# A change to a kernel

A Trainium2 kernel in raw Bass for eight cores. Each change is traced through the code before it is run; then its result is given, and at the end why.

## The inputs

From the reference program:

~~~python
kernel_name = 'mk_sandwich_d1_jaxref_r8_0d72cb'
_drawn_inputs = setup_inputs
def setup_inputs(seed: int=0):
    np.random.seed(seed)
    _w = jnp.asarray
    def _L0_attn_setup():
        import jax, jax.numpy as jnp
        import numpy as np
        HEADS = 16
        DIM_HEAD = 64
        key = jax.random.key(seed)
        ks = jax.random.split(key, 5)
        b, n, dim = (4, 256, 128)
        return {'x': jax.random.normal(ks[0], (b, n, dim), dtype=jnp.float32), 'Wq': jax.random.normal(ks[1], (dim, HEADS * DIM_HEAD), dtype=jnp.float32) * dim ** (-0.5), 'Wkv': jax.random.normal(ks[2], (dim, DIM_HEAD), dtype=jnp.float32) * dim ** (-0.5), 'null_kv': jax.random.normal(ks[3], (DIM_HEAD,), dtype=jnp.float32), 'Wout': jax.random.normal(ks[4], (HEADS * DIM_HEAD, dim), dtype=jnp.float32) * (HEADS * DIM_HEAD) ** (-0.5)}
    _L0_attn_in = _L0_attn_setup()
    def _L0_ffn_setup():
        import jax, jax.numpy as jnp
        import numpy as np
        DIM = 128
        HIDDEN = 512
        E = 8
        K = 2
        def _ffn_hidden(h, multiple_of=32):
            h = int(2 * h / 3)
            return multiple_of * ((h + multiple_of - 1) // multiple_of)
        EXP_HID = _ffn_hidden(HIDDEN)
        SH_HID = _ffn_hidden(HIDDEN // 2)
        def _swiglu(t, a, b, c):
            return jax.nn.silu(t @ a) * (t @ c) @ b
        key = jax.random.key(seed)
        ks = jax.random.split(key, 8)
        def xavier(k, shape, fan_in, fan_out):
            lim = np.sqrt(6.0 / (fan_in + fan_out)).astype(np.float32)
            return jax.random.uniform(k, shape, jnp.float32, -lim, lim)
        return {'x': jax.random.normal(ks[0], (2, 256, DIM), jnp.float32), 'gate_w': xavier(ks[1], (E, DIM), DIM, E), 'w1': xavier(ks[2], (E, DIM, EXP_HID), DIM, EXP_HID), 'w2': xavier(ks[3], (E, EXP_HID, DIM), EXP_HID, DIM), 'w3': xavier(ks[4], (E, DIM, EXP_HID), DIM, EXP_HID), 'sw1': xavier(ks[5], (DIM, SH_HID), DIM, SH_HID), 'sw2': xavier(ks[6], (SH_HID, DIM), SH_HID, DIM), 'sw3': xavier(ks[7], (DIM, SH_HID), DIM, SH_HID)}
    _L0_ffn_in = _L0_ffn_setup()
    _d = {'L0_attn_x': _L0_attn_in['x'], 'L0_attn_Wq': _L0_attn_in['Wq'], 'L0_attn_Wkv': _L0_attn_in['Wkv'], 'L0_attn_null_kv': _L0_attn_in['null_kv'], 'L0_attn_Wout': _L0_attn_in['Wout'], 'L0_ffn_gate_w': _L0_ffn_in['gate_w'], 'L0_ffn_w1': _L0_ffn_in['w1'], 'L0_ffn_w2': _L0_ffn_in['w2'], 'L0_ffn_w3': _L0_ffn_in['w3'], 'L0_ffn_sw1': _L0_ffn_in['sw1'], 'L0_ffn_sw2': _L0_ffn_in['sw2'], 'L0_ffn_sw3': _L0_ffn_in['sw3']}
    _x0 = _d['L0_attn_x']
    _d['L0_attn_x'] = jax.random.normal(jax.random.fold_in(jax.random.key(seed), 1), (2, 1024, 128), dtype=_x0.dtype)
    del _x0
    return _d
def setup_inputs(seed=0):
    import zlib
    import numpy as np
    out = dict(_drawn_inputs(seed))
    spreads = {}
    factors = {}
    for name, (base, spread) in spreads.items():
        noise = np.random.default_rng([zlib.crc32(name.encode()), seed]).standard_normal(out[name].shape)
        drawn = base * np.exp(spread * noise) if base else spread * noise
        out[name] = jnp.asarray(drawn.astype(out[name].dtype))
    for name, factor in factors.items():
        out[name] = (out[name] * factor).astype(out[name].dtype)
    return out
~~~

## The kernel

This version passes the check below. Parts that the changes do not touch are left out, as marked.

~~~python
from contextlib import ExitStack
import numpy as np
import concourse.bass as bass
from concourse import mybir
F32 = mybir.dt.float32
F32R = mybir.dt.float32r
BF16 = mybir.dt.bfloat16
ALU = mybir.AluOpType
ACT = mybir.ActivationFunctionType
AX_X = mybir.AxisListType.X
CORES = 8
P = 128
CH = 512
EPS = 1e-5
MASKED = -1.0e38
LOWEST = -3.0e38
def pieces_of_hidden(experts, hid, shared_hid):
    shared = [(c, min(P, shared_hid - c), None) for c in range(0, shared_hid, P)]
    pieces = shared[:1]
    owners = []
    for c in range(0, experts * hid, P):
        owner = (c // hid, (c + P - 1) // hid)
        if owner[0] != owner[1] or owner not in owners:
            owners.append(owner)
        pieces.append((shared_hid + c, P, len(owners) - 1))
    return pieces + shared[1:]
def wide_parts(p, dh, experts, tiles, heads, group):
    def spans(sizes):
        ends = np.cumsum(sizes)
        return [(int(e) - n, int(e)) for e, n in zip(ends, sizes)]
    return spans([p, 2 * dh, experts, 1, tiles]), spans([p, heads * (group + 2), p + 2, heads])
def gate_patterns(experts, hid):
    patterns = []
    for c in range(0, experts * hid, P):
        owner = (c + np.arange(P)) // hid
        if owner[0] != owner[-1] or not patterns or patterns[-1][-1] != owner[0] or patterns[-1][0] != owner[0]:
            patterns.append(owner)
    return patterns
def sandwich_layer(nc, x_own, x_keys, wq, wide_f, wide_b, wout, w_up, sw2, w2, select, out):
    TOK, D = x_own.shape
    N = x_keys.shape[0]
    DH = 64
    HEADS = wq.shape[1] // DH
    QH = 4
    QUADS = HEADS // QH
    PAIRS = HEADS // 2
    KB = N // P
    STRIDE = N // TOK
    TB = TOK // P
    GQ = P // QH
    E = select.shape[0] - 32
    UNITS_UP = w_up.shape[2]
    SHID = sw2.shape[0]
    HID = w2.shape[0] // E
    K_SCALE = float(DH) ** -0.5
    assert D == P and DH == 64 and N == 2 * CH and TB == 2 and GQ * KB == TOK and KB == 8
    PIECES = pieces_of_hidden(E, HID, SHID)
    NPC = len(PIECES)
    SHARED = [i for i, (_, _, gate) in enumerate(PIECES) if gate is None]
    gated = {i: n for n, i in enumerate(i for i in range(NPC) if i not in SHARED)}
    GATES = select.shape[1]
    COLS = QH * TOK
    HALF = COLS // 2
    first_of = [max(0, GQ * kb - 2) for kb in range(KB)]
    ORDER = [[0], [4, 7], [6, 5], [3], [2], [1]]
    BLOCKED = [[(0, 0), (1, 0)], [(2, 0), (3, 0), (4, 0)], [(0, 1), (1, 1)], [(2, 1), (3, 1)], [(4, 1), (5, 1)],
# ... lines 67 to 73 left out
    S, SPQ = len(steps), len(ORDER)
    NPB = 3
    LQ = SPQ * (QUADS - 1)
    BLOCK_STEPS = sum(parts[0][1] == 0 for parts in BLOCKED)
    def total(parts):
        return sum(QH * (t1 - t0) for _, t0, t1 in parts)
    def others(s):
        return [part for part in steps[s][1] if part[0]]
    def has_fix(s):
        return any(kb == KB - 1 for kb, _, _ in steps[s][1])
# ... lines 84 to 92 left out
        seen = P * (g + 1) + 2
# ... lines 94 to 99 left out
    U = len(units)
    SLOTS = 1 + max(u[3] for u in units)
    MB = 3
    FIRST_FILL = {1: ["max"] * 3, 2: ["max"] * 5, 3: ["max"] * 5, 4: ["max"] * 1, 5: ["mt", "q"]}
    WARM = (12, 3, 1, 8, 3, 1)
    FILL = {0: ["max"] * 3, 1: ["max"] * 4, 2: ["max"] * 4, 3: ["max"] * 3, 4: ["mt", "den"], 5: ["q"]}
# ... lines 106 to 123 left out
    HALF_UNITS, TURN_AT = sum(u[0] < KB // 2 for u in units), 7
# ... lines 125 to 131 left out
    KEYS_AT_A_TIME = ((0, KB // 4), (KB // 4, KB // 2), (KB // 2, KB))
    NORM_ENGINE = ["dve", "dve", "act", "dve"] * 2
    NORM_NO = [NORM_ENGINE[:t + 1].count(engine) for t, engine in enumerate(NORM_ENGINE)]
    NCHUNK = 8
    CW = UNITS_UP // NCHUNK
    assert CW * NCHUNK == UNITS_UP
    with ExitStack() as ctx:
        def sb(name, shape, dt=F32):
            return ctx.enter_context(nc.sbuf_tensor(name, shape, dt))
        def sem(name):
            return ctx.enter_context(nc.semaphore(name))
# ... lines 143 to 157 left out
        keys_both = sb("keys_both", [P, 2, N + 2], F32R)
        k_hi, k_lo = keys_both[:, 0, :], keys_both[:, 1, :]
        v_sb, v_fix = sb("v_sb", [P, KB, DH]), sb("v_fix", [1, DH])
        q_split = sb("q_split", [P, 2, COLS], F32R)
        q_hi = sb("q_hi", [P, 2, COLS], F32R)
        probs = sb("probs", [P, NPB, 2, HALF])
        probs_fix = sb("probs_fix", [1, 2, QH])
# ... lines 165 to 183 left out
        NRAW = 4
# ... lines 185 to 190 left out
        BEHIND = min(NPC - 1, early_pieces.shape[1] - NPC)
        assert BEHIND + keys_pieces.shape[1] >= NPC and all(rows == P for _, rows, _ in PIECES[:-1])
        def down_low_part(i0, i1):
            return early_pieces[:, NPC + i0:NPC + i1, :] if i1 <= BEHIND else keys_pieces[:, i0 - BEHIND:i1 - BEHIND, :]
        NH, NHS = NPB * COLS // TOK, 2 * COLS // TOK
        hidden_hi, hidden_lo = [part[:].rearrange("p q (c n) -> p (q c) n", n=TOK) for part in (q_hi, q_split)]
        down_sb = sb("down_sb", [P, TOK])
        silu_sb, hidden = sb("silu_sb", [P, 3, TOK]), probs[:].rearrange("p s r (c n) -> p (s r c) n", n=TOK)
        result = sb("result", [P, TB, D])
        scores = ctx.enter_context(nc.psum_tensor("scores", [P, 2, 2, CH], F32))
        o_ps = ctx.enter_context(nc.psum_tensor("o_ps", [P, CH], F32))
        misc = ctx.enter_context(nc.psum_tensor("misc", [P, MB, CH], F32))
# ... lines 203 to 206 left out
        down_loaded = sem("down_loaded")
        up_loaded = [sem(f"up_loaded{c}") for c in range(NCHUNK)]
        vec = sem("vec")
        var_ready, sqrt_done, norm_done = sem("var_ready"), sem("sqrt_done"), sem("norm_done")
        rstd_ready, shift_ready, norm_act = sem("rstd_ready"), sem("shift_ready"), sem("norm_act")
        wout_centered, squared = sem("wout_centered"), sem("squared")
        x1_ready, x1_done = sem("x1_ready"), sem("x1_done")
        eps_ready, tables_set = sem("eps_ready"), sem("tables_set")
        turned, t_high, t_low = sem("turned"), sem("t_high"), sem("t_low")
        consts_ready, weights_high, weights_low = sem("consts_ready"), sem("weights_high"), sem("weights_low")
        kv_filled, kv_high, kv_copied, kv_low = sem("kv_filled"), sem("kv_high"), sem("kv_copied"), sem("kv_low")
        v_turned, v_copied = sem("v_turned"), sem("v_copied")
        minus_ready, q_left = sem("minus_ready"), sem("q_left")
        q_filled, q_high, q_copied, q_low = sem("q_filled"), sem("q_high"), sem("q_copied"), sem("q_low")
        unit_filled, unit_max, m_ready = sem("unit_filled"), sem("unit_max"), sem("m_ready")
        mt_filled, rows_ready = sem("mt_filled"), sem("rows_ready")
        scores_ready, probs_ready, fix_ready = sem("scores_ready"), sem("probs_ready"), sem("fix_ready")
        av_done, o_copied, summed, sums_ready = sem("av_done"), sem("o_copied"), sem("summed"), sem("sums_ready")
        den_filled, den_turned, inv_small, inv_wide = (sem("den_filled"), sem("den_turned"), sem("inv_small"),
                                                       sem("inv_wide"))
        inv_ready, o_done, proj_filled = sem("inv_ready"), sem("o_done"), sem("proj_filled")
        up_high, up_low = sem("up_high"), sem("up_low")
        logits_filled, logits_shifted, exp_done = sem("logits_filled"), sem("logits_shifted"), sem("exp_done")
        comb_ready, comb_turned, comb_high, comb_low = (sem("comb_ready"), sem("comb_turned"), sem("comb_high"),
                                                        sem("comb_low"))
        wide_filled, wide_copied = sem("wide_filled"), sem("wide_copied")
        down_high, down_low, hidden_high, hidden_low = (sem("down_high"), sem("down_low"), sem("hidden_high"),
                                                        sem("hidden_low"))
        down_copied, end_turned = sem("down_copied"), sem("end_turned")
        up_filled, silu_done, hidden_ready, scaled, down_done = (sem("up_filled"), sem("silu_done"),
                                                                 sem("hidden_ready"), sem("scaled"), sem("down_done"))
        result_ready, stored = sem("result_ready"), sem("stored")
        block = ctx.enter_context(nc.Block())
        KV_BANKS, V_BANKS = (scores[:, 1, 1, :], o_ps[:]), (o_ps[:], scores[0:1, 1, 1, 0:DH])
        O_LAST, DEN_LAST = [misc[:, use_no[kind, QUADS - 1, i] % MB, :] for kind, i in (("o", 1), ("den", 0))]
        O_BANKS = (o_ps[:], O_LAST)
        PROJ_BANKS = (misc[:, use_no["proj", QUADS - 1, 0] % MB, :], o_ps[:])
        TURN_BANKS = [scores[:, 1, t, 0:P] for t in range(TB)]
        LOGIT_BANK, WIDE_BANKS = DEN_LAST, (PROJ_BANKS[0], O_LAST)
        DOWN_BANK = o_ps[:, 0:TOK]
        END_BANKS = (DEN_LAST[:, 0:D], PROJ_BANKS[0][:, 0:D])
        def step_cols(s):
            return scores[:, s % 2, :, :].rearrange("p b n -> p (b n)")
        def query_bank(q):
            return misc[:, use_no["q", q, 0] % MB, :] if q else scores[:, 1, 0, :]
        def queries_of(part, q, odd):
            return part[:, q % 2, :].rearrange("p (t r a) -> p r a t", r=2, a=QH // 2)[:, odd]
        def own_tokens(part):
            return part.rearrange("p (k n) -> p k n", k=KB)[:, :, 0:GQ]
        def up_bank(i):
            bank = O_LAST
            if i != UP_BANKS:
                n = i - (i > UP_BANKS)
                bank = scores[:, n // 2 % 2, n % 2, :]
            return bank.rearrange("p (m n) -> p m n", m=2)
        def chunk(c):
            return slice(c * CW, (c + 1) * CW)
        HIGH_AT = {1: (0, 1), 3: (2,), 4: (3,), 7: (4,), 9: (5,), 13: (6,), 15: (7,)}
        LOW_ON_POOL = {3: 2, 5: 3, 8: 4, 10: 5}
        LOW_FIRST = 2
        COPY_AT = 2
        UP_BANKS, WIDEN_AT = 4, 6
        FIRST_AT = (8, 9, 12)
        LAG = 10
        SPLIT_LAG, SPLIT_END, CLOSING = 7, 3, 6
# ... lines 272 to 275 left out
        DOWN_CUT = [(0, BEHIND), (BEHIND, 2 * BEHIND), (2 * BEHIND, NPC - 1), (NPC - 1, NPC)]
        DOWN_AT = {LQ - 5: (0,), LQ - 3: (1,), LQ - 1: (2, 3)}
        QW = QH * DH
        def chunks_for(i):
            c0, rows, _ = PIECES[i]
            return (c0 + rows - 1) // CW + 1
        def tiles_of(engine, tiles=range(KB)):
            return [t for t in tiles if NORM_ENGINE[t] == engine]
        def add_up(eng, s):
            q, parts = steps[s]
            eng.wait_ge(probs_ready, s + 1)
            eng.wait_ge(av_done, (s if parts[0][0] == 0 else SPQ * q) + 1)
            off, n = 0, sums_after[s] - len(others(s))
            for kb, t0, t1 in others(s):
                w = QH // 2 * (t1 - t0)
                eng.wait_ge(summed, n) if n else None
                acc = psums[:, q % 2, :, QH // 2 * t0:QH // 2 * t1]
                eng.tensor_tensor(acc, acc, probs[:, step_no[s] % NPB, :, off:off + w], ALU.add).then_inc(summed, 1)
                off, n = off + w, n + 1
# ... lines 295 to 313 left out
                                 ).then_inc(down_loaded, 16)
                if c >= NRAW:
                    sp.wait_ge(up_low, c - NRAW + 1)
                sp.dma_start(wu_raw[:, c % NRAW, :, :], w_up[:, :, chunk(c)]).then_inc(up_loaded[c], 16)
            for t in range(TB):
                sp.wait_ge(result_ready, t + 1)
                sp.dma_start(out[t * P:(t + 1) * P, :], result[:, t, :]).then_inc(stored, 16)
            sp.wait_ge(stored, 16 * TB)
        DOWN_LOADS = 16 * (len(SHARED) + 1)
        @block.gpsimd
        def _(pool):
            pool.memset(key_scale[:], K_SCALE)
            pool.memset(eps_sb[:], EPS).then_inc(eps_ready, 1)
            pool.memset(m_all[:], 0.0)
            pool.memset(m_part[:], LOWEST).then_inc(consts_ready, 1)
            def low(n, low_part, raw, high):
                pool.wait_ge(weights_high, n)
                pool.tensor_tensor(low_part, raw, high.bitcast(F32), ALU.subtract).then_inc(weights_low, 1)
            def low_experts(c):
                pool.wait_ge(up_high, c + 1)
                pool.tensor_tensor(wu_lo[:, :, chunk(c)], wu_raw[:, c % NRAW, :, :],
                                   wu_hi[:, :, chunk(c)].bitcast(F32), ALU.subtract).then_inc(up_low, 1)
            low(1, wkv_lo[:], wkv_raw, wkv_hi[:])
            low(2, wq_lo[:, 0:QW], wq_raw[:, 0:QW], wq_hi[:, 0:QW])
            low(3, wq_lo[:, QW:], wq_raw[:, QW:], wq_hi[:, QW:])
            for h in range(2):
                pool.wait_ge(kv_high, 2 + h)
                pool.wait_ge(kv_copied, 2 + h)
                keys = slice(1 + h * CH if h else 0, 1 + (h + 1) * CH)
                pool.tensor_tensor(k_lo[0:DH, keys], kf[:, keys], k_hi[0:DH, keys].bitcast(F32), ALU.subtract
                                   ).then_inc(kv_low, 1)
            low(4, gate_lo[:], gate_raw, gate_hi[:])
            for c in range(LOW_FIRST):
                low_experts(c)
            for s in range(LQ):
                q = s // SPQ
                if others(s):
                    add_up(pool, s)
                if s % SPQ == SPQ - 1:
                    pool.wait_ge(summed, sums_after[s])
                    pool.wait_ge(fix_ready, q + 1)
                    last = psums[0:1, q % 2, :, HALF - QH // 2:HALF]
                    pool.tensor_tensor(last, last, probs_fix[:, q % 2, :].rearrange("p (r a) -> p r a", r=2), ALU.add
                                       ).then_inc(sums_ready, 1)
                if s in LOW_ON_POOL:
# ... lines 359 to 361 left out
            for s in range(LQ, LQ + BLOCK_STEPS):
                add_up(pool, s)
            low_experts(NCHUNK - 1)
            pool.wait_ge(scores_ready, S)
            for n, (i0, i1) in enumerate(DOWN_CUT):
                rows = PIECES[i0][1]
                pool.wait_ge(down_high, n + 1)
                pool.tensor_tensor(down_low_part(i0, i1)[0:rows], down_w[0:rows, i0:i1, :],
                                   down_hi[0:rows, i0:i1, :].bitcast(F32), ALU.subtract).then_inc(down_low, 1)
            pool.wait_ge(x1_ready, TB)
            pool.tensor_tensor(x1[:], x1_rest[:], x_mean[:].broadcast_to([P, TB, D]), ALU.add).then_inc(x1_done, 1)
            for i, (_, rows, gate) in enumerate(PIECES):
                if gate is None:
                    continue
                pool.wait_ge(hidden_ready, i + 1)
                pool.wait_ge(wide_copied, gate // 2 + 1)
                pool.tensor_tensor(hidden[0:rows, i % NH, :], hidden[0:rows, i % NH, :], comb_wide[0:rows, gate, :],
                                   ALU.mult).then_inc(scaled, 1)
        @block.scalar
        def _(act):
            def deviations(n, first, tiles):
                act.wait_ge(var_ready, n)
                act.activation(std[:, first:first + tiles], mv[:, first:first + tiles, 1], ACT.Sqrt, bias=eps_sb[:]
                               ).then_inc(sqrt_done, 1)
            def sum_squares(n, src):
                act.activation(squares[:], src, ACT.Square, accum_out=square_sum[:, n:n + 1]).then_inc(squared, 1)
                act.wait_ge(squared, n + 1)
            def square_roots(n, end):
                act.activation(std[:, n:end], square_sum[:, n:end], ACT.Sqrt, bias=eps_sb[:], scale=1.0 / D
                               ).then_inc(sqrt_done, 1)
            def load_table(n, func):
                act.activation(scratch[:, n:n + 1], eps_sb[0:1, :], func).then_inc(tables_set, 1)
            def high_tokens(n, dst, bank):
                act.wait_ge(turned, n)
                act.activation(dst, bank, ACT.Copy).then_inc(t_high, 1)
            def high_queries(q):
                bank = query_bank(q).rearrange("p (a n) -> p a n", a=2)
                act.wait_ge(q_filled, q + 1)
                for odd in range(2 if q else 1):
                    act.activation(queries_of(q_split, q, odd)[0:DH], bank[odd * DH:(odd + 1) * DH, :, :], ACT.Copy
                                   ).then_inc(q_high, 1)
            def copy_queries(q, cols=slice(0, COLS)):
                act.wait_ge(q_high, 2 * (q + 1))
                act.activation(q_hi[0:DH, q % 2, cols], q_split[0:DH, q % 2, cols].bitcast(F32), ACT.Copy
                               ).then_inc(q_copied, 1)
            def high_experts(c):
                act.wait_ge(up_loaded[c], 16)
                act.activation(wu_hi[:, :, chunk(c)], wu_raw[:, c % NRAW, :, :], ACT.Copy).then_inc(up_high, 1)
            def high_down(n):
                if n == 0:
                    act.wait_ge(down_loaded, DOWN_LOADS)
                    act.wait_ge(q_filled, QUADS)
                i0, i1 = DOWN_CUT[n]
                rows = PIECES[i0][1]
                act.activation(down_hi[0:rows, i0:i1, :], down_w[0:rows, i0:i1, :], ACT.Copy).then_inc(down_high, 1)
            def take_heads(q, src, dst):
                if q >= 2:
                    act.wait_ge(o_done, q - 1)
                act.activation(dst, src, ACT.Copy).then_inc(o_copied, 1)
            def take_block(t):
                half = slice(t * HALF // 2, (t + 1) * HALF // 2)
                act.wait_ge(av_done, LQ + BLOCK_STEPS if t == 0 else S)
                take_heads(QUADS - 1, O_BANKS[t][:, half], o_sb[:, (QUADS - 1) % 2, half])
            act.wait_ge(eps_ready, 1)
            load_table(0, ACT.Sqrt)
# ... lines 427 to 445 left out
            def high_keys(h):
                act.wait_ge(kv_filled, h + 1)
                act.activation(k_hi[:, 1 + h * CH:1 + (h + 1) * CH], KV_BANKS[h], ACT.Copy, scale=K_SCALE
                               ).then_inc(kv_high, 1)
# ... lines 450 to 467 left out
            for s, (q, parts) in enumerate(steps):
                pos = s % SPQ
                act.wait_ge(scores_ready, s + 1)
                def exponential(dst, c0, c1):
                    src = step_cols(s)[:, c0:c1].rearrange("p (t r a) -> p r t a", r=2, a=QH // 2)
                    return act.activation(dst.rearrange("p r (t a) -> p r t a", a=QH // 2), src, ACT.Exp)
                first = 0
                if parts[0][0] == 0:
                    _, t0, t1 = parts[0]
                    if q >= 2 and t0 == 0:
                        act.wait_ge(den_filled, q - 1)
                    first = QH * (t1 - t0)
                    done = exponential(psums[:, q % 2, :, QH // 2 * t0:QH // 2 * t1], 0, first)
                if others(s):
                    if step_no[s] >= NPB:
                        old = slot_step[step_no[s] - NPB]
                        act.wait_ge(av_done, old + 1)
                        act.wait_ge(summed, sums_after[old])
                    done = exponential(probs[:, step_no[s] % NPB, :, 0:(total(parts) - first) // 2], first,
                                       total(parts))
                done.then_inc(probs_ready, 1)
                if has_fix(s):
                    act.activation(probs_fix[:, q % 2, :], step_cols(s)[0:1, total(parts):total(parts) + QH], ACT.Exp
                                   ).then_inc(fix_ready, 1)
                if pos == 0 and q:
                    act.wait_ge(av_done, s)
                    take_heads(q - 1, o_ps[:], o_sb[:, (q - 1) % 2, :])
                if s == LQ + BLOCK_STEPS:
                    take_block(0)
                for kind, of, _ in fill_of(q).get(pos, []):
                    if kind == "q":
                        high_queries(of)
                if pos == COPY_AT and q < QUADS - 1:
                    copy_queries(q + 1)
                for c in HIGH_AT.get(s, ()):
# ... lines 503 to 522 left out
            def silu(i):
                rows = PIECES[i][1]
                act.wait_ge(up_filled, i + 1)
                if i >= 3:
                    act.wait_ge(hidden_ready, i - 2)
                act.activation(silu_sb[0:rows, i % 3, :], up_bank(i)[0:rows, 0, :], ACT.Silu).then_inc(silu_done, 1)
            def high_hidden(i):
                rows, gate = PIECES[i][1:]
                if gate is None:
                    act.wait_ge(hidden_ready, i + 1)
                else:
                    act.wait_ge(scaled, gated[i] + 1)
                if i >= NHS:
                    act.wait_ge(down_done, i - NHS + 1)
                act.activation(hidden_hi[0:rows, i % NHS, :], hidden[0:rows, i % NH, :], ACT.Copy
                               ).then_inc(hidden_high, 1)
# ... lines 539 to 562 left out
        def _(pe):
            def take(use):
                n = use_no[use]
                if n >= MB:
# ... lines 567 to 571 left out
                    elif kind == "mt":
                        pe.wait_ge(rows_ready, 2 * q + i + 1)
                    else:
                        pe.wait_ge(den_turned, q + 1)
                return misc[:, n % MB, :]
            def queries(q):
                bank = take(("q", q, 0)) if q else query_bank(0)
                for weights, tokens in ((wq_hi, xk_hi), (wq_lo, xk_hi), (wq_hi, xk_lo)):
                    if q == 0:
                        pe.wait_ge(t_high if tokens is xk_hi else t_low, 2)
                    for j in range(2):
                        mm = pe.matmul(bank[:, j * TOK:(j + 1) * TOK], weights[:, (2 * q + j) * P:(2 * q + j + 1) * P],
                                       own_tokens(tokens), start=j == 0 and weights is wq_hi and tokens is xk_hi,
                                       stop=tokens is xk_lo, skip_group_check=True)
                mm.then_inc(q_filled, 1)
            def maximum_unit(q, i):
# ... lines 588 to 595 left out
                if masked:
                    mm = pe.matmul(bank[:, n - P - 2:n], identb, maskn, start=False, stop=True,
                                   skip_group_check=True)
                mm.then_inc(unit_filled, 1)
            def turn_maxima(q, half=1):
                pe.wait_ge(m_ready, q + half + 1)
                bank = take(("mt", q, half))
                pe.matmul(bank[DH:DH + KB, 0:P], m_all[:], ident, start=True, stop=True).then_inc(mt_filled, 1)
            def denominators(q):
                pe.wait_ge(sums_ready, q + 1)
                bank = take(("den", q, 0))
                for h in range(2):
                    mm = pe.matmul(bank[h * DH:(h + 1) * DH, :], key_scale[:], psums[:, q % 2, h, :], start=True,
                                   stop=True, skip_group_check=True)
                mm.then_inc(den_filled, 1)
            def score(s):
                q, parts = steps[s]
                par = q % 2
                if s % SPQ == 0:
                    pe.wait_ge(q_low, 2 * (q + 1))
                if s >= 2:
                    pe.wait_ge(probs_ready, s - 1)
                    if has_fix(s - 2):
                        pe.wait_ge(fix_ready, steps[s - 2][0] + 1)
                at, made = 0, []
                for kb, t0, t1 in parts:
                    first = GQ * kb - 2
                    masked = QH * max(0, GQ * (kb + 1) - t0)
                    mask = maskt[:, QH * (t0 - first):] if masked else None
                    end, col = at + QH * (t1 - t0), QH * t0
                    while at < end:
                        n = min(end, (at // CH + 1) * CH) - at
                        made.append((kb, step_cols(s)[:, at:at + n], slice(col, col + n), mask, min(masked, n)))
                        at, col, masked = at + n, col + n, 0
                def high(kb, dst, cols, mask, masked):
                    pe.matmul(dst, k_hi[:, kb * P:(kb + 1) * P], q_split[:, par, cols], start=True, stop=False)
                def low(kb, dst, cols, mask, masked):
                    mm = pe.matmul(dst, k_lo[0:DH + KB, kb * P:(kb + 1) * P], q_hi[0:DH + KB, par, cols], start=False,
                                   stop=True)
                    if masked:
                        mm = pe.matmul(dst[:, 0:masked], identb, mask[:, 0:masked], start=False, stop=True,
                                       skip_group_check=True)
                    return mm
                second = any(t1 > P for _, _, t1 in parts)
                if s % SPQ == 0 or s in (BLOCK_STEPS, LQ + BLOCK_STEPS):
                    for part in made:
                        high(*part)
                    if q == 0:
                        pe.wait_ge(kv_low, 2)
                    pe.wait_ge(q_copied, q + (2 if q or second else 1))
                    for kb, dst, cols, mask, masked in made:
                        pe.wait_ge(rows_ready, 2 * q + (2 if cols.stop > COLS // 2 else 1))
                        mm = low(kb, dst, cols, mask, masked)
                else:
                    if s % SPQ == 1:
                        pe.wait_ge(rows_ready, 2 * q + (2 if second else 1))
                    for part in made:
                        high(*part)
                        mm = low(*part)
                if has_fix(s):
                    dst, last = step_cols(s)[0:1, at:at + QH], slice(COLS - QH, COLS)
                    pe.matmul(dst, k_hi[:, N:N + 1], q_split[:, par, last], start=True, stop=False)
                    pe.matmul(dst, k_lo[0:DH + KB, N:N + 1], q_hi[0:DH + KB, par, last], start=False, stop=True)
                    mm = pe.matmul(dst, identb[0:1, 0:1], maskf[0:1, :], start=False, stop=True, skip_group_check=True)
                mm.then_inc(scores_ready, 1)
            def weigh(s):
                q, parts = steps[s]
                pe.wait_ge(probs_ready, s + 1)
                if s % SPQ == 0 and q:
                    pe.wait_ge(o_copied, q)
                bank = o_ps[:]
                if s >= LQ + BLOCK_STEPS:
                    bank = take(("o", q, 1)) if s == LQ + BLOCK_STEPS else O_LAST
                off = 0
                for kb, t0, t1 in parts:
                    w, dst = QH // 2 * (t1 - t0), slice(QH // 2 * t0, QH // 2 * t1)
                    for odd in range(2):
                        src = (probs[:, step_no[s] % NPB, odd, off:off + w] if kb else psums[:, q % 2, odd, dst])
                        mm = pe.matmul(bank[odd * DH:(odd + 1) * DH, dst], v_sb[:, kb, :], src, start=kb == 0,
                                       stop=False, skip_group_check=True)
                    off += w if kb else 0
                if has_fix(s):
                    pe.wait_ge(fix_ready, q + 1)
                    for odd in range(2):
                        mm = pe.matmul(bank[odd * DH:(odd + 1) * DH, HALF - QH // 2:HALF], v_fix[:],
                                       probs_fix[:, q % 2, odd * QH // 2:(odd + 1) * QH // 2], start=False,
                                       stop=False, skip_group_check=True)
                mm.then_inc(av_done, 1)
            def denominators_of_block(t):
                q, half = QUADS - 1, slice(t * HALF // 2, (t + 1) * HALF // 2)
                pe.wait_ge(summed, sums_after[LQ + BLOCK_STEPS - 1 if t == 0 else S - 1])
                if t == 0:
                    take(("den", q, 0))
                else:
                    pe.wait_ge(den_turned, QUADS)
                for odd in range(2):
                    mm = pe.matmul(DEN_LAST[odd * DH:(odd + 1) * DH, half], key_scale[:], psums[:, q % 2, odd, half],
                                   start=True, stop=t == 0, skip_group_check=True)
                return mm
            def denominators_of_last_step():
                q, off = QUADS - 1, 0
                for kb, t0, t1 in others(S - 1):
                    w = QH // 2 * (t1 - t0)
                    for odd in range(2):
                        pe.matmul(DEN_LAST[odd * DH:(odd + 1) * DH, QH // 2 * t0:QH // 2 * t1], key_scale[:],
                                  probs[:, step_no[S - 1] % NPB, odd, off:off + w], start=False, stop=True,
                                  skip_group_check=True)
                    off += w
                for odd in range(2):
                    mm = pe.matmul(DEN_LAST[odd * DH:(odd + 1) * DH, HALF - QH // 2:HALF], key_scale[0:1, :],
                                   probs_fix[:, q % 2, odd * QH // 2:(odd + 1) * QH // 2], start=False, stop=True,
                                   skip_group_check=True)
                return mm
            def project(t, pairs, done=False):
                for p in pairs:
                    mm = pe.matmul(PROJ_BANKS[t][:, 0:D], heads_out[:, p, t * P:(t + 1) * P], wout_sb[:, p, :],
                                   start=p == 0, stop=p == PAIRS - 1)
                if done:
                    mm.then_inc(proj_filled, 1)
            def keep_warm(n, bank):
                some = key_scale[:].bitcast(BF16)
                for _ in range(n):
                    pe.matmul(bank.rearrange("p (j n) -> p j n", j=CH // P), some,
                              some.unsqueeze(1).broadcast_to([P, CH // P, P]), start=True, stop=True,
                              skip_group_check=True)
# ... lines 721 to 723 left out
            for t in range(KB):
                pe.wait_ge(norm_act if NORM_ENGINE[t] == "act" else norm_done, NORM_NO[t])
                mm = pe.transpose(scores[:, 0, t * P // CH, t * P % CH:t * P % CH + P], xn[:, t, :], ident)
                if (t + 1) * P % CH == 0:
                    mm.then_inc(turned, 1)
            def keys_of(h, weights, tokens, first=False, last=False):
                return pe.matmul(KV_BANKS[h], weights[:], tokens[:, h * CH:(h + 1) * CH], start=first, stop=last)
            pe.wait_ge(weights_low, 2)
            pe.wait_ge(consts_ready, 2)
# ... lines 733 to 737 left out
            pe.wait_ge(t_low, 1)
            keys_of(0, wkv_hi, xk_lo, last=True).then_inc(kv_filled, 1)
            queries(0)
            keys_of(1, wkv_hi, xk_lo, last=True).then_inc(kv_filled, 1)
            keep_warm(WARM[1], misc[:, MB - 1, :])
            for i in range(U):
                maximum_unit(0, i)
                if i == 2:
                    pe.wait_ge(minus_ready, 1)
                    for odd in range(2):
                        mm = pe.matmul(query_bank(0).rearrange("p (a n) -> p a n", a=2),
                                       minus_ident[:, (1 - odd) * DH:(1 - odd) * DH + P],
                                       queries_of(q_split, 0, odd)[0:DH], start=False, stop=True, skip_group_check=True)
                    mm.then_inc(q_left, 1)
                if i == HALF_UNITS:
                    pe.wait_ge(kv_copied, 3)
                    pe.transpose(V_BANKS[1], kf[:, N:N + 1], ident[0:DH, 0:DH])
                    for kb in range(KB):
                        mm = pe.transpose(V_BANKS[0][:, kb * DH:(kb + 1) * DH], kf[:, kb * P:(kb + 1) * P],
                                          ident[0:DH, 0:DH])
                    mm.then_inc(v_turned, 1)
# ... lines 759 to 773 left out
            def make(q, pos, part):
                for kind, of, i in fill_of(q).get(pos, [])[part]:
                    if kind == "q":
                        queries(of)
                    elif kind == "max":
                        maximum_unit(of, i)
                    elif kind == "mt":
                        turn_maxima(of)
                    else:
                        denominators(of)
# ... lines 784 to 811 left out
            def logits_of(t, parts):
                for tokens, gate in parts:
                    mm = pe.matmul(LOGIT_BANK[:, t * E:(t + 1) * E], tokens[:, t * P:(t + 1) * P], gate[:],
                                   start=t == 0 and tokens is xo_hi and gate is gate_hi, stop=tokens is xo_lo,
                                   skip_group_check=True)
                return mm
# ... lines 818 to 831 left out
            def up(i):
# ... lines 833 to 838 left out
                for weights, tokens in ((wu_hi, xo_hi), (wu_lo, xo_hi), (wu_hi, xo_lo)):
                    if i == 0 and tokens is xo_lo:
                        logits_of(1, ((xo_hi, gate_hi), (xo_hi, gate_lo)))
                        pe.wait_ge(t_low, 4)
                        logits_of(1, ((xo_lo, gate_hi),)).then_inc(logits_filled, 1)
                    for m in range(2):
                        mm = pe.matmul(up_bank(i)[0:rows, m, :], weights[:, m, c0:c0 + rows], tokens[:],
                                       start=m == 0 and weights is wu_hi and tokens is xo_hi, stop=tokens is xo_lo,
                                       skip_group_check=True)
                mm.then_inc(up_filled, 1)
            def down(i):
                rows = PIECES[i][1]
                parts = ((down_hi[:, i, :], hidden_hi, hidden_high),
                         (down_low_part(i, i + 1)[:, 0, :], hidden_hi, hidden_high),
                         (down_hi[:, i, :], hidden_lo, hidden_low))
                for n, (weights, units_part, ready) in enumerate(parts):
                    pe.wait_ge(ready, i + 1)
                    mm = pe.matmul(DOWN_BANK, weights[0:rows], units_part[0:rows, i % NHS, :],
                                   start=i == 0 and n == 0, stop=i == NPC - 1 and n == len(parts) - 1)
                mm.then_inc(down_done, 1)
            def spread_gate():
                pe.wait_ge(comb_ready, 1)
                for t in range(TB):
                    mm = pe.transpose(WIDE_BANKS[0][0:E, t * P:(t + 1) * P], comb[:, t, :], ident)
                mm.then_inc(comb_turned, 1)
            def widen(k):
                pe.wait_ge(comb_low, 1)
                pe.wait_ge(sel_ready, 1)
                if k >= 2:
                    pe.wait_ge(wide_copied, k - 1)
                elif k == 1:
                    pe.wait_ge(hidden_ready, UP_BANKS + 1)
                for j in range(2):
                    mm = pe.matmul(WIDE_BANKS[k % 2][:, j * TOK:(j + 1) * TOK], sel[:, 2 * k + j, :], comb_t[:],
                                   start=True, stop=True)
                mm.then_inc(wide_filled, 1)
# ... lines 875 to 891 left out
        def _(dve):
            links = [0]
            def link(ins):
                links[0] += 1
                ins.then_inc(vec, 1)
                dve.wait_ge(vec, links[0])
            def aggregate(first, tiles):
                for t in range(first, first + tiles):
                    done = dve.bn_aggr(mv[:, t, :], stats[:, t, :])
                done.then_inc(var_ready, 1)
            def low_tokens(n, dst, bank, high):
                dve.wait_ge(t_high, n)
                dve.tensor_tensor(dst, bank, high.bitcast(F32), ALU.subtract).then_inc(t_low, 1)
            def low_queries(q):
                bank = query_bank(q).rearrange("p (a n) -> p a n", a=2)
                for odd in range(2):
                    part = queries_of(q_split, q, odd)
                    dve.wait_ge(q_high, 2 * q + odd + 1)
                    dve.tensor_tensor(part[DH:P], bank[odd * DH:(odd + 1) * DH, :, :], part[0:DH].bitcast(F32),
                                      ALU.subtract).then_inc(q_low, 1)
            def maxima(q, i):
                g, _, n, slot, _ = units[i]
                dve.wait_ge(unit_filled, U * q + i + 1)
                if i == 0 and q:
                    dve.wait_ge(m_ready, q + 1)
                dve.tensor_reduce(m_part[:, g, slot:slot + 1], misc[:, use_no["max", q, i] % MB, 0:n], AX_X, ALU.max
                                  ).then_inc(unit_max, 1)
            def whole_maxima(q, groups=slice(0, KB), n=U):
                dve.wait_ge(unit_max, U * q + n)
                if q or groups.start:
                    dve.wait_ge(mt_filled, q + 1 if q else 1)
                dve.tensor_reduce(m_all[:, groups], m_part[:, groups, :], AX_X, ALU.max).then_inc(m_ready, 1)
            def spread_rows(q, half):
                turned_max = misc[DH:DH + KB, use_no["mt", q, half if q == 0 else 1] % MB, 0:P]
                dve.wait_ge(mt_filled, half + 1 if q == 0 else q + 2)
                if q >= 2:
                    dve.wait_ge(scores_ready, SPQ * (q - 1))
                rows = q_hi[DH:DH + KB, q % 2, :].rearrange("p (g n) -> p g n", g=KB)
                groups = slice(half * KB // 2, (half + 1) * KB // 2)
                dve.tensor_tensor(rows[:, groups, :], turned_max.unsqueeze(1).broadcast_to([KB, KB // 2, P]),
                                  delta_sb[DH:DH + KB, groups].unsqueeze(2).broadcast_to([KB, KB // 2, P]), ALU.mult
                                  ).then_inc(rows_ready, 1)
            def normalize(n, bank, cols, pairs, tokens):
                source = o_sb[:, min(n, QUADS - 1) % 2, cols]
                small = slice(cols.start // 32, cols.stop // 32)
                dve.wait_ge(den_filled, n + 1)
                dve.transpose(den_t[:, cols], bank[:, cols]).then_inc(den_turned, 1)
                dve.wait_ge(den_turned, n + 1)
                dve.reciprocal(inv_16[:, small], den_t[:, cols.start:cols.stop:32]).then_inc(inv_small, 1)
                dve.wait_ge(inv_small, n + 1)
                dve.tensor_copy(den_t[:, cols].rearrange("p (j k) -> p j k", k=32),
                                inv_16[:, small].unsqueeze(2).broadcast_to([P, small.stop - small.start, 32])
                                ).then_inc(inv_wide, 1)
                dve.wait_ge(inv_wide, n + 1)
                dve.transpose(inv[:, cols], den_t[:, cols]).then_inc(inv_ready, 1)
                dve.wait_ge(inv_ready, n + 1)
                dve.wait_ge(o_copied, n + 1)
                if n == 0:
                    dve.wait_ge(sel_ready, 1)
                dve.tensor_tensor(heads_out[:, pairs, tokens], source.rearrange("p (t a) -> p a t", a=QH // 2),
                                  inv[:, cols].rearrange("p (t a) -> p a t", a=QH // 2), ALU.mult).then_inc(o_done, 1)
            def normalize_quad(q):
                normalize(q, misc[:, use_no["den", q, 0] % MB, :], slice(0, HALF), slice(2 * q, 2 * q + 2),
                          slice(0, TOK))
            def normalize_block(t):
                normalize(QUADS - 1 + t, DEN_LAST, slice(t * HALF // 2, (t + 1) * HALF // 2),
                          slice(PAIRS - 2, PAIRS), slice(t * P, (t + 1) * P))
            def find_mean(mean, src):
                link(dve.tensor_reduce(mean, src, AX_X, ALU.add))
                link(dve.tensor_scalar(mean, mean, 1.0 / D, None, ALU.mult))
            def without_mean(dst, src, mean, rows):
                return dve.tensor_tensor(dst, src, mean.broadcast_to([P, rows, D]), ALU.subtract)
            dve.memset(k_lo[DH:DH + KB, :].bitcast(F32), 1.0)
            dve.memset(k_lo[0:DH, N + 1:N + 2].bitcast(F32), 0.0)
            dve.memset(minus_ident[:, 0:DH].bitcast(F32), 0.0)
            dve.memset(minus_ident[:, 2 * DH:].bitcast(F32), 0.0)
            dve.memset(k_hi[:, N + 1:N + 2].bitcast(F32), 0.0)
            dve.memset(comb_t[:].bitcast(F32), 0.0).then_inc(consts_ready, 1)
            def statistics(part):
                dve.wait_ge(keys_loaded[part], 16)
                for t in range(*KEYS_AT_A_TIME[part]):
                    done = dve.bn_stats(stats[:, t, :], xk_sb[:, t, :])
                return done
            def scales(h):
                half = slice(h * HK, (h + 1) * HK)
                dve.wait_ge(sqrt_done, h + 1)
                dve.reciprocal(rstd[:, half], std[:, half]).then_inc(rstd_ready, 1)
                dve.wait_ge(rstd_ready, h + 1)
                dve.scalar_tensor_tensor(out=shift[:, half], in0=mv[:, half, 0], scalar=-1.0, in1=rstd[:, half],
                                         op0=ALU.mult, op1=ALU.mult).then_inc(shift_ready, 1)
            HK = KB // 2
            statistics(0)
            link(statistics(1))
            aggregate(0, HK)
            done = statistics(2)
            scales(0)
            link(done)
            aggregate(HK, HK)
            for h in range(2):
# ... lines 991 to 1011 left out
            for q in range(QUADS - 1):
# ... lines 1013 to 1017 left out
                for pos in range(SPQ):
                    for kind, of, i in fill_of(q).get(pos, []):
# ... lines 1020 to 1025 left out
                        elif kind == "mt":
                            for half in range(2):
                                spread_rows(of, half)
                        elif kind == "den":
                            if of == 0:
                                dve.wait_ge(sel_loaded, 16)
                                dve.tensor_copy(sel[:].rearrange("e g n -> e (g n)"), sel_raw).then_inc(sel_ready, 1)
                            normalize_quad(of)
            def reciprocals(n, done, end):
                dve.wait_ge(sqrt_done, done)
                link(dve.reciprocal(rstd[:, n:end], std[:, n:end]))
            def norm_of_heads(t):
                reciprocals(t, 3 + t, t + 1)
                dve.scalar_tensor_tensor(out=x1_rest[:, t, :], in0=PROJ_BANKS[t][:, 0:D], scalar=rstd[:, t:t + 1],
                                         in1=x_rest[:, t, :], op0=ALU.mult, op1=ALU.add).then_inc(x1_ready, 1)
            def norm_of_residual(t):
                n = TB + t
                reciprocals(n, 3 + n, n + 1)
                dve.tensor_scalar(xn[:, t, :], x1_rest[:, t, :], rstd[:, n:n + 1], None, ALU.mult
                                  ).then_inc(norm_done, 1)
            without_mean(wout_sb[:], wout_sb[:], w_mean[:], PAIRS).then_inc(wout_centered, 1)
            link(without_mean(x_rest[:], x_sb[:], x_mean[:], TB))
            link(dve.tensor_scalar(take_mean[:], ident, -1.0 / D, None, ALU.add))
            normalize_quad(QUADS - 2)
            for s in range(LQ + BLOCK_STEPS, S - 1):
# ... lines 1051 to 1062 left out
            ps = LOGIT_BANK[:, 0:TB * E].rearrange("p (t e) -> p t e", e=E)
            link(dve.tensor_reduce(low[:], ps, AX_X, ALU.max))
            dve.tensor_tensor(logits[:], ps, low[:].unsqueeze(2).broadcast_to([P, TB, E]), ALU.subtract
                              ).then_inc(logits_shifted, 1)
            dve.wait_ge(exp_done, 1)
            link(dve.tensor_reduce(low[:], rest[:], AX_X, ALU.add))
            link(dve.reciprocal(low[:], low[:]))
            link(dve.tensor_tensor(comb[:], rest[:], low[:].unsqueeze(2).broadcast_to([P, TB, E]), ALU.mult))
            for t in range(TB):
# ... lines 1072 to 1078 left out
            def product(i):
                rows = PIECES[i][1]
                dve.wait_ge(silu_done, i + 1)
                if i >= NH:
                    dve.wait_ge(hidden_low, i - NH + 1)
                dve.tensor_tensor(hidden[0:rows, i % NH, :], silu_sb[0:rows, i % 3, :], up_bank(i)[0:rows, 1, :],
                                  ALU.mult).then_inc(hidden_ready, 1)
            def low_hidden(i):
                rows = PIECES[i][1]
                dve.wait_ge(hidden_high, i + 1)
                dve.tensor_tensor(hidden_lo[0:rows, i % NHS, :], hidden[0:rows, i % NH, :],
                                  hidden_hi[0:rows, i % NHS, :].bitcast(F32), ALU.subtract).then_inc(hidden_low, 1)
# ... lines 1091 to 1105 left out
def kernel(L0_attn_x, L0_attn_Wq, L0_attn_Wkv, L0_attn_null_kv, L0_attn_Wout, L0_ffn_gate_w, L0_ffn_w1, L0_ffn_w2,
# ... lines 1107 to 1112 left out
    B, N, D = x.shape
    per = CORES // B
    E, _, HID = L0_ffn_w1.shape
    QH, KB = 4, N // P
    GQ = P // QH
    def side_by_side(shared, w):
        return np.concatenate([np.asarray(shared), np.asarray(w).transpose(1, 0, 2).reshape(D, E * HID)], axis=1)
# ... lines 1120 to 1122 left out
        for half in (0, 32):
            select[half + owner, g, np.arange(P)] = 1
    same = {
        "wq": np.asarray(L0_attn_Wq),
        "wide_f": None, "wide_b": None, "wout": np.asarray(L0_attn_Wout),
        "w_up": np.ascontiguousarray(np.stack([side_by_side(L0_ffn_sw1, L0_ffn_w1),
                                               side_by_side(L0_ffn_sw3, L0_ffn_w3)], axis=1)),
        "sw2": np.asarray(L0_ffn_sw2), "w2": np.asarray(L0_ffn_w2).reshape(E * HID, D), "select": select,
    }
    null = np.asarray(L0_attn_null_kv)
    DH = null.shape[0]
    spans_f, spans_b = wide_parts(P, DH, E, KB, QH, GQ)
    def wide(spans, parts, dtype):
        a = np.zeros((P, spans[-1][1]), dtype)
        for (c0, c1), (r0, part) in zip(spans, parts):
            a[r0:r0 + part.shape[0], c0:c1] = part
        return a
# ... lines 1140 to 1144 left out
    for core in range(CORES):
# ... lines 1146 to 1148 left out
        seen = np.concatenate([tile[-1:] - P, tile, tile[:1] + P])
# ... lines 1150 to 1159 left out
    args = [nc.dram_tensor(name, a.shape, mybir.dt.from_np(a.dtype), kind="ExternalInput").ap()
            for name, a in in_maps[0].items()]
    args.append(nc.dram_tensor("out", (N // per, D), F32, kind="ExternalOutput").ap())
# ... lines 1163 to 1165 left out
    for core in range(CORES):
# ... lines 1167 to 1170 left out
~~~

## The check

Each version is built for the chip and then run in the instruction-level simulator with its race detector on. The run must end, and the outputs must be finite and agree with the reference within bounds. A version can fail by a data race, a semaphore race, a deadlock, NaN or inf, wrong values, a read of memory that it has not written, or a refusal by the build. The simulator fills memory that was never written with NaN and refuses most reads of bytes that still belong to an earlier tile.

## Change 1, to the kernel above

~~~diff
--- before.py
+++ after.py
@@ -219,7 +219,7 @@
         minus_ready, q_left = sem("minus_ready"), sem("q_left")
         q_filled, q_high, q_copied, q_low = sem("q_filled"), sem("q_high"), sem("q_copied"), sem("q_low")
         unit_filled, unit_max, m_ready = sem("unit_filled"), sem("unit_max"), sem("m_ready")
-        mt_filled, rows_ready = sem("mt_filled"), sem("rows_ready")
+        mt_filled, rows_ready, rows_cleared = sem("mt_filled"), sem("rows_ready"), sem("rows_cleared")
         scores_ready, probs_ready, fix_ready = sem("scores_ready"), sem("probs_ready"), sem("fix_ready")
         av_done, o_copied, summed, sums_ready = sem("av_done"), sem("o_copied"), sem("summed"), sem("sums_ready")
         den_filled, den_turned, inv_small, inv_wide = (sem("den_filled"), sem("den_turned"), sem("inv_small"),
@@ -326,6 +326,7 @@
             pool.memset(eps_sb[:], EPS).then_inc(eps_ready, 1)
             pool.memset(m_all[:], 0.0)
             pool.memset(m_part[:], LOWEST).then_inc(consts_ready, 1)
+            pool.memset(q_hi[:].bitcast(F32), 0.0).then_inc(rows_cleared, 1)
             def low(n, low_part, raw, high):
                 pool.wait_ge(weights_high, n)
                 pool.tensor_tensor(low_part, raw, high.bitcast(F32), ALU.subtract).then_inc(weights_low, 1)
@@ -402,6 +403,7 @@
                                    ).then_inc(q_high, 1)
             def copy_queries(q, cols=slice(0, COLS)):
                 act.wait_ge(q_high, 2 * (q + 1))
+                act.wait_ge(rows_cleared, 1)
                 act.activation(q_hi[0:DH, q % 2, cols], q_split[0:DH, q % 2, cols].bitcast(F32), ACT.Copy
                                ).then_inc(q_copied, 1)
             def high_experts(c):
@@ -630,7 +632,7 @@
                 def high(kb, dst, cols, mask, masked):
                     pe.matmul(dst, k_hi[:, kb * P:(kb + 1) * P], q_split[:, par, cols], start=True, stop=False)
                 def low(kb, dst, cols, mask, masked):
-                    mm = pe.matmul(dst, k_lo[0:DH + KB, kb * P:(kb + 1) * P], q_hi[0:DH + KB, par, cols], start=False,
+                    mm = pe.matmul(dst, k_lo[:, kb * P:(kb + 1) * P], q_hi[:, par, cols], start=False,
                                    stop=True)
                     if masked:
                         mm = pe.matmul(dst[:, 0:masked], identb, mask[:, 0:masked], start=False, stop=True,
@@ -655,7 +657,7 @@
                 if has_fix(s):
                     dst, last = step_cols(s)[0:1, at:at + QH], slice(COLS - QH, COLS)
                     pe.matmul(dst, k_hi[:, N:N + 1], q_split[:, par, last], start=True, stop=False)
-                    pe.matmul(dst, k_lo[0:DH + KB, N:N + 1], q_hi[0:DH + KB, par, last], start=False, stop=True)
+                    pe.matmul(dst, k_lo[:, N:N + 1], q_hi[:, par, last], start=False, stop=True)
                     mm = pe.matmul(dst, identb[0:1, 0:1], maskf[0:1, :], start=False, stop=True, skip_group_check=True)
                 mm.then_inc(scores_ready, 1)
             def weigh(s):
@@ -926,6 +928,8 @@
                 dve.wait_ge(mt_filled, half + 1 if q == 0 else q + 2)
                 if q >= 2:
                     dve.wait_ge(scores_ready, SPQ * (q - 1))
+                if q < 2 and half == 0:
+                    dve.wait_ge(rows_cleared, 1)
                 rows = q_hi[DH:DH + KB, q % 2, :].rearrange("p (g n) -> p g n", g=KB)
                 groups = slice(half * KB // 2, (half + 1) * KB // 2)
                 dve.tensor_tensor(rows[:, groups, :], turned_max.unsqueeze(1).broadcast_to([KB, KB // 2, P]),
@@ -961,6 +965,7 @@
                 link(dve.tensor_scalar(mean, mean, 1.0 / D, None, ALU.mult))
             def without_mean(dst, src, mean, rows):
                 return dve.tensor_tensor(dst, src, mean.broadcast_to([P, rows, D]), ALU.subtract)
+            link(dve.memset(k_lo[DH:P, :].bitcast(F32), 0.0))
             dve.memset(k_lo[DH:DH + KB, :].bitcast(F32), 1.0)
             dve.memset(k_lo[0:DH, N + 1:N + 2].bitcast(F32), 0.0)
             dve.memset(minus_ident[:, 0:DH].bitcast(F32), 0.0)
~~~

### Trace

1. Hunks in order.
 - A semaphore `rows_cleared` is created.
 - Pool zeroes all of `q_hi` (128 partitions, 2 x COLS) and increments `rows_cleared`.
 - ACT's `copy_queries` waits for it.
 - `low` in `score` widens `k_lo` and `q_hi` from rows 0:72 to 0:128.
 - The fix matmul on column N does the same.
 - `spread_rows` waits for `rows_cleared` when q < 2 and half is 0.
 - DVE gains a linked memset of `k_lo[DH:P, :]` to 0.0 before the memset of rows 64:72 to 1.0.

2. Sizes. TOK = 256, so COLS = 4 x 256 = 1024 and `q_hi` is 2048 fp32 elements per partition. `k_lo` is `keys_both[:, 1, :]`, 1026 elements. DH + KB = 64 + 8 = 72. The new contraction rows are 72 to 127 on both operands. No buffer grows.

3. Are rows 72:128 of `k_lo` written before PE reads them? `link(dve.memset(k_lo[DH:P, :]...))` covers rows 64:128 and columns 0 to 1025. Reads touch kb*128 to (kb+1)*128 for kb 0 to 7, which is columns 0 to 1023, and `N:N+1`, column 1024. All are covered. PE performs `pe.wait_ge(consts_ready, 2)` before its key work. Only the Pool `m_part` memset and the DVE `comb_t` memset are shown giving that semaphore its two increments, and the DVE one comes after the linked memset has completed.

4. Could the 1.0 rows end as 0.0? The two memsets overlap in rows 64:72. The first passes through `link`: `links[0]` becomes 1, the instruction increments `vec`, and DVE waits for 1. The second memset therefore starts after the first has landed. Later links count from 2 upward through the same list, so `vec` values still match one per link.

5. Does the zeroing hit the low part of the keys? Pool writes `k_lo[0:DH, keys]`, rows 0:64; the new memset starts at row 64. The two are disjoint.

6. Are rows 72:128 of `q_hi` written before PE reads them? Their shown writer in this phase is the Pool memset. For q = 0, PE waits `q_copied` for 1 or 2. Each such increment comes from an ACT copy issued after `act.wait_ge(rows_cleared, 1)`, so the memset precedes the read. `rows_ready` gives a second path through DVE. The memset covers both parities, so q = 1, 2 and 3 read the same zeros; neither the copies (rows 0:64) nor `spread_rows` (64:72) touch them again.

7. Can the Pool memset overwrite a copy or the maxima? `copy_queries` waits in every call. In `spread_rows`, q = 0 half 0 waits, and the `mt` loop runs half 0 before half 1 on DVE's one queue; q = 1 waits again. For q = 2, DVE has already seen the semaphore. The q = 0 calls lie in left-out lines, but a half 1 there also needs `mt_filled` at 2, one turn later than half 0's. `rows_cleared` only reaches 1 and has one increment, so no other increment can satisfy these waits.

8. Could these waits close a cycle? The Pool memset itself waits for nothing and stands before Pool's first `weights_high` wait. ACT and DVE wait for an instruction that always finishes. `low(1, ...)` on Pool is merely later.

9. Late reuse: `hidden_hi` is a view of `q_hi`, written by ACT in `high_hidden` over up to 128 rows. Its ordering after the score matmuls must hold for the same instructions that already read rows 0:72; ACT passes `scores_ready` for every s. Pool writes `keys_pieces` after `pool.wait_ge(scores_ready, S)`. Whether a left-out line puts another early view over these buffers cannot be seen.

10. Values. Rows 72:128 contribute 0 x 0 and the former 72 rows are unchanged. NaN cannot enter, since both sides are written.

11. Operand legality. Pool's memset is into SBUF, which it may write. DVE's starts at partition 64 with 64 rows, the same start as the existing 8-row memset. Both use the fp32 bitcast already used on `k_lo` and `comb_t`. A contraction of 128 rows fits the array, and `high` already uses it. The output regions and `start`/`stop` flags are unchanged, so the accumulation in PSUM that the Trainium skill describes is the same. One more semaphore stays within the 256 on the core, of which some are reserved.

12. Weighing. The riskiest access is PE's read of `q_hi` rows 72:128, closed by `act.wait_ge(rows_cleared, 1)` ahead of the `q_copied` increment; the overlapping `k_lo` memsets are closed by `link`. What remains is an unseen alias. The forecast is a pass.

Verdict before the run: it passes the check (chance of passing: 90 in 100).

### Result

The version passed the check. It also gave the right result on a Trainium2 chip.

## Why change 1 passed

A near version failed with a data race:

~~~text
RaceCondition: Serialization hazard (Pool instruction with Q7 core 4 writing SBUF partitions 64-79 then Pool instruction with Q7 core 0 writing SBUF partitions 64-79): the earlier instruction is Pool instruction #8 and engine Pool is only synchronized with Pool instructions through #4 when the current instruction issues; two Q7 cores both reading, or both writing, the same 16 SBUF partitions at the same time can corrupt data and hang the Pool engine (seen on trn2 hardware). Make the Pool engine wait for the earlier instruction's completion before it issues the current one.
Earlier instruction:
[cut]
~~~

From that version to this one:

~~~diff
--- before.py
+++ after.py
@@ -327,7 +327,5 @@
             pool.memset(m_all[:], 0.0)
             pool.memset(m_part[:], LOWEST).then_inc(consts_ready, 1)
-            for q in range(2):
-                done = pool.memset(q_hi[DH:P, q, :].bitcast(F32), 0.0)
-            done.then_inc(rows_cleared, 1)
+            pool.memset(q_hi[:].bitcast(F32), 0.0).then_inc(rows_cleared, 1)
             def low(n, low_part, raw, high):
                 pool.wait_ge(weights_high, n)
@@ -406,4 +404,5 @@
             def copy_queries(q, cols=slice(0, COLS)):
                 act.wait_ge(q_high, 2 * (q + 1))
+                act.wait_ge(rows_cleared, 1)
                 act.activation(q_hi[0:DH, q % 2, cols], q_split[0:DH, q % 2, cols].bitcast(F32), ACT.Copy
                                ).then_inc(q_copied, 1)
~~~

The change could most easily have broken on the Pool queue. No wait separates the opening Pool memsets, and the deciding rule is the message's: two Q7 cores may not both be writing the same 16 partitions unless Pool has waited for the earlier instruction. The Trainium skill's "GPSIMD Engine Reference" supplies the basis, that consecutive Pool instructions are no barrier between cores.

The near version wrote `pool.memset(q_hi[DH:P, q, :].bitcast(F32), 0.0)`. That operand starts at partition 64, so core 0 writes 64-79. A preceding memset starting at partition 0 has core 4 on 64-79. The message names exactly that order, core 4 then core 0, with Pool synchronized only through #4 while the earlier instruction is #8. The pair is likely the `m_part` memset and the first `q_hi` memset; different tensors do not help, because the hazard goes by partitions.

`pool.memset(q_hi[:].bitcast(F32), 0.0).then_inc(rows_cleared, 1)` starts at partition 0, so each core keeps its own 16 partitions throughout. It now also zeroes rows 0:64, which ACT writes, and `act.wait_ge(rows_cleared, 1)` in `copy_queries` orders the copies behind it. In `spread_rows`, `dve.wait_ge(rows_cleared, 1)` orders rows 64:72.

The trace in hindsight. The forecast was right. Steps 6 and 7 closed the real ordering risks: PE's read of rows 72:128, and the memset against the ACT copies and DVE rows. Step 4 closed the overlapping `k_lo` memsets. The Pool check is missing: step 11 says only "Pool's memset is into SBUF, which it may write", and step 8 only that the memset "waits for nothing". Neither compares its start partition with the memsets in front of it, which is the place the near version failed. Steps 7 and 9 rested partly on left-out lines, the q = 0 calls of `spread_rows` and possible early views; the result settles both for this version.

To carry over. When a Pool instruction is added behind another with no wait between them, work out from each operand's start partition which Q7 core serves which 16 partitions, even if the tensors differ. If the operand is widened to start at 0, check that writers of the extra rows wait for it.
